# A change to a kernel

A Trainium2 kernel in raw Bass. Each change is traced through the code before it is run; then its result is given, and at the end why.

## The inputs

From the reference program:

~~~python
kernel_name = 'mk_perceiver_d1_seqx_r8_d314b1'
~~~

The reference program's inputs, by name, type and shape:

~~~text
x: float32 [16, 32, 512]
ctx_4096: float32 [16, 512, 512]
L0_xattn_x1_scale: float32 [1]
L0_xattn_x1_zp: float32 [1]
L0_xattn_x2_scale: float32 [1]
L0_xattn_x2_zp: float32 [1]
L0_attn_wq: float32 [512, 512]
L0_attn_bq: float32 [512]
L0_attn_wk: float32 [512, 512]
L0_attn_bk: float32 [512]
L0_attn_wv: float32 [512, 512]
L0_attn_bv: float32 [512]
L0_attn_wl: float32 [512, 512]
L0_attn_bl: float32 [512]
L0_ffn_A_w: float32 [512, 512]
L0_ffn_B_w: float32 [512, 512]
L0_ffn_Wq_w: float32 [16, 512]
L0_ffn_keys: float32 [64, 16]
~~~

## The kernel

This version passes the check below. Parts that the changes do not touch are left out, as marked.

~~~python
from contextlib import ExitStack
import concourse.bass as bass
from concourse import mybir
ALU = mybir.AluOpType
ACT = mybir.ActivationFunctionType
AX_X = mybir.AxisListType.X
F32 = mybir.dt.float32
BF16 = mybir.dt.bfloat16
F16 = mybir.dt.float16
U8 = mybir.dt.uint8
U32 = mybir.dt.uint32
P = 128
Q = 32
LN_EPS = 1e-5
CENTER = 128.0
NEG = -3.0e38
TOP_K = 16
S = Q // 2
CUT = 26
E_SCALE = 16384.0
SCALING = 2.0
RAW_SLOTS = 4
U8_SLOTS = 4
BF_SLOTS = 4
def view(ap, offset, dims):
    return bass.AP(ap.tensor, ap.offset + offset, [ap.ap[0]] + dims)
def build(nc, x, ctx, quant_in, biases_in, wqT, wkT, wvT, aT, bT, wrT, keysT, out):
    NB, L, D = x.shape
    TILES = NB * L // P
    BPT = P // L
    KC = D // P
    E, RD = keysT.shape[1], keysT.shape[0]
    RANK = aT.shape[1] // E
    H = 32
    HD = D // H
    LW = L + 1
    assert L == Q and H == Q and HD == 16 and ctx.shape == (NB, D, D)
    with ExitStack() as stack:
        def sb(name, shape, dt=F32):
            return stack.enter_context(nc.sbuf_tensor(name, shape, dt))
        def ps(name, shape, dt=F32):
            return stack.enter_context(nc.psum_tensor(name, shape, dt))
        def sem(name):
            return stack.enter_context(nc.semaphore(name))
# ... lines 45 to 75 left out
        sem_q1T_ready = sem("q1T_ready")
# ... lines 77 to 83 left out
        sem_x1_ready = sem("x1_ready")
# ... lines 85 to 88 left out
        sem_h2_ready = sem("h2_ready")
        sem_h2_transposed = sem("h2_transposed")
# ... lines 91 to 120 left out
        sem_ln3_mean = sem("ln3_mean")
        sem_ln3_eps = sem("ln3_eps")
        sem_ln3_rstd = sem("ln3_rstd")
        sem_ln3_shift = sem("ln3_shift")
        sem_h3_ready = sem("h3_ready")
        sem_h3_transposed = sem("h3_transposed")
        sem_h3T_ready = sem("h3T_ready")
# ... lines 128 to 130 left out
        sem_r_copied = sem("r_copied")
# ... lines 132 to 141 left out
        sem_z_gated = sem("z_gated")
        sem_zg_transposed = sem("zg_transposed")
        sem_zgT_ready = sem("zgT_ready")
        sem_out_done = sem("out_done")
        sem_y_ready = sem("y_ready")
        ctx_in = [sem(f"ctx_in{i}") for i in range(RAW_SLOTS)]
        def words(t):
            return t[:, :].bitcast(U32)
        wq, wk, wv, wa, wb = (sb(n, [P, KC, D]) for n in ("wq", "wk", "wv", "wa", "wb"))
# ... lines 151 to 153 left out
        ident = sb("ident", [P, P])
# ... lines 155 to 162 left out
        x_sb = sb("x_sb", [P, TILES, D])
# ... lines 164 to 177 left out
        h2 = sb("h2", [P, D])
# ... lines 179 to 199 left out
        h3 = sb("h3", [P, D])
        h3T = sb("h3T", [P, KC, P])
# ... lines 202 to 210 left out
        zg = sb("zg", [P, D])
        zgT = sb("zgT", [P, KC, P])
# ... lines 213 to 219 left out
        ps_t1 = ps("ps_t1", [P, 512])
        ps_t = [ps_t0, ps_t1]
        PW = 2 * BPT * LW
# ... lines 223 to 227 left out
        def centred(n):
            by_vector = sum(m <= n for m in vector_centres)
            return (sem_ctx_bf, by_vector) if n in vector_centres else (sem_ctx_bf_pool, n + 1 - by_vector)
        def product_bank(step, tile):
            return (ps_a, ps_b)[(5 * tile + step) % 2]
        block = stack.enter_context(nc.Block())
        @block.sync
        def _(sp):
            def load_ctx(n):
                if n >= RAW_SLOTS:
                    sp.wait_ge(sem_ctx_u8, n - RAW_SLOTS + 1)
                sp.dma_start(raw[:, n % RAW_SLOTS, :], ctx_dram[n]).then_inc(ctx_in[n % RAW_SLOTS], 16)
            sp.dma_start(x_sb[:, 0, :], x_dram[:, 0, :]).then_inc(sem_x_in, 16)
            for n in range(BPT):
                load_ctx(n)
            sp.dma_start(x_sb[:, 1:, :], x_dram[:, 1:, :]).then_inc(sem_x_rest_in, 16)
            sp.dma_start(wq[:, :, :], chunked(wqT)).then_inc(sem_wq_in, 16)
            sp.dma_start(biases[:, :, :], biases_in.partition_broadcast(P)).then_inc(sem_biases_in, 16)
            sp.dma_start(wk[:, :, :], chunked(wkT)).then_inc(sem_wk_in, 16)
            sp.dma_start(wv[:, :, :], chunked(wvT)).then_inc(sem_wv_in, 16)
            for n in range(BPT, BPT + 4):
                load_ctx(n)
            sp.dma_start(wr[:, :, :], chunked(wrT)).then_inc(sem_router_in, 16)
            sp.dma_start(keys[:, :], keysT).then_inc(sem_router_in, 16)
            sp.dma_start(wa[:, :, :], chunked(aT)).then_inc(sem_a_in, 16)
            sp.dma_start(wb[:, :, :], chunked(bT)).then_inc(sem_b_in, 16)
            for n in range(BPT + 4, NB):
                load_ctx(n)
            for t in range(TILES):
                sp.wait_ge(sem_y_ready, t + 1)
                sp.dma_start(out_dram[:, t, :], x_sb[:, t, :]).then_inc(sem_y_out, 16)
            sp.wait_ge(sem_y_out, 16 * TILES)
        @block.gpsimd
        def _(pool):
            nc.gpsimd.memset(ident[:, :], 0.0).then_inc(sem_identity_mask, 1)
            pool.wait_ge(sem_identity_mask, 1)
            nc.gpsimd.affine_select(out=ident[:, :], in_=ident[:, :], compare_op=ALU.not_equal, fill=1.0, base=0,
                                    pattern=[[-1, P]], channel_multiplier=1).then_inc(sem_identity, 1)
            nc.gpsimd.memset(minus_half[:, :], -0.5).then_inc(sem_identity_mask, 1)
            pool.wait_ge(sem_identity, 1)
            nc.gpsimd.tensor_copy(ident_bf[:, :], ident[:, :]).then_inc(sem_identity_bf, 1)
            pool.wait_ge(sem_identity_mask, 2)
            nc.gpsimd.memset(q1T[:, :, :, :, L:LW], 1.0).then_inc(sem_ones_q1, 1)
            def rsqrt(norm, t, mean_sem, eps_sem, rstd_sem):
                pool.wait_ge(mean_sem, t + 1)
                nc.gpsimd.tensor_scalar(var_eps[:, norm, t:t + 1], mean_var[:, norm, t, 1:2], LN_EPS, None,
                                        ALU.add).then_inc(eps_sem, 1)
                pool.wait_ge(eps_sem, t + 1)
                nc.gpsimd.tensor_tensor(rstd[:, norm, t:t + 1], var_eps[:, norm, t:t + 1], minus_half[:, :],
                                        ALU.pow).then_inc(rstd_sem, 1)
            def center_ctx(n):
                if n >= NB:
                    return
                pool.wait_ge(sem_ctx_u8, n + 1)
                if n >= BF_SLOTS:
                    pool.wait_ge(sem_stage1_done, n - BF_SLOTS + 1)
                nc.gpsimd.tensor_scalar(cbf[:, n % BF_SLOTS, :, :], cu8[:, n % U8_SLOTS, :], -CENTER, 1.0,
                                        ALU.add, ALU.mult).then_inc(sem_ctx_bf_pool, 1)
            def take_hi(t, src, hi, hi_sem, rest_sem):
                pool.wait_ge(hi_sem, t + 1)
                nc.gpsimd.tensor_tensor(src, src, hi, ALU.subtract).then_inc(rest_sem, 1)
            def make_lo(t, rest, mid, lo, rest_sem, mid_sem, lo_sem):
                pool.wait_ge(rest_sem, t + 1)
                pool.wait_ge(mid_sem, t + 1)
                nc.gpsimd.tensor_tensor(lo, rest, mid, ALU.subtract).then_inc(lo_sem, 1)
            def finish_norm_3(t):
                rsqrt(2, t, sem_ln3_mean, sem_ln3_eps, sem_ln3_rstd)
                pool.wait_ge(sem_ln3_rstd, t + 1)
                nc.gpsimd.tensor_scalar(ln3_shift[:, t:t + 1], mean_var[:, 2, t, 0:1], rstd[:, 2, t:t + 1], -1.0,
                                        ALU.mult, ALU.mult).then_inc(sem_ln3_shift, 1)
            def residual_2(t):
                pool.wait_ge(sem_o_recip, t + 1)
                pool.wait_ge(sem_v_diag, 2 * BPT * (t + 1))
                nc.gpsimd.tensor_tensor(attn[:, :].rearrange("p (h d) -> p h d", d=HD), oT[:, :, 0:HD],
                                        view(o_recip[:, :], 0, [[1, H], [0, HD]]), ALU.mult).then_inc(sem_o_scaled, 1)
                pool.wait_ge(sem_o_scaled, t + 1)
                nc.gpsimd.tensor_tensor(x_sb[:, t, :], attn[:, :], x_sb[:, t, :], ALU.add).then_inc(sem_x2_ready, 1)
            heads = lambda ap: ap.rearrange("p (h d) -> p h d", d=HD)
            rsqrt(0, 0, sem_ln1_mean, sem_ln1_eps, sem_ln1_rstd)
# ... lines 307 to 311 left out
                rsqrt(0, t, sem_ln1_mean, sem_ln1_eps, sem_ln1_rstd)
            half_heads = [[HD * H // 2, 2], [HD, H // 2], [1, HD]]
            for t in range(TILES + 1):
                if t < TILES:
                    take_hi(t, heads(q_sb[:, :]), view(q_pack[:, :], 0, [[2 * Q, H], [2, HD]]), sem_q_hi, sem_q_rest)
                if t == TILES:
                    finish_norm_3(t - 1)
                    break
                make_lo(t, heads(q_sb[:, :]), view(q_pack[:, :], Q, [[2 * Q, H], [2, HD]]),
                        view(q_pack[:, :], 1, [[2 * Q, H], [2, HD]]), sem_q_rest, sem_q_mid, sem_q_lo)
                if t >= 1:
                    finish_norm_3(t - 1)
                take_hi(t, heads(k_sb[:, :]), view(k_pack[:, :], 0, [[2 * Q, H], [2, HD]]), sem_k_hi, sem_k_rest)
                make_lo(t, view(k_sb[:, :], 0, half_heads), view(k_pack[:, :], 1, [[H * Q, 2], [2 * Q, H // 2], [2, HD]]),
                        view(k_pack_lo[:, :], 2 * HD, [[1, 2], [2 * Q, H // 2], [2, HD]]),
                        sem_k_rest, sem_k_mid, sem_k_lo)
                if t == 0:
                    center_ctx(BPT)
# ... lines 330 to 342 left out
        def _(act):
            def quantise_x(t):
                act.wait_ge(sem_ln1_done, t + 1)
                if t == 0:
                    act.wait_ge(sem_recip, 1)
                if t >= 2:
                    act.wait_ge(sem_q1_ready, t - 1)
                nc.scalar.activation(h1_u8[:, t % 2, :], h1[:, t % 2, :], ACT.Identity, bias=sc_in[:, 1:2],
                                     scale=sc_recip[:, 0:1]).then_inc(sem_x_u8, 1)
            def quantise_ctx(n):
                if n >= NB:
                    return
                act.wait_ge(ctx_in[n % RAW_SLOTS], 16 * (n // RAW_SLOTS + 1))
                if n >= U8_SLOTS:
                    act.wait_ge(*centred(n - U8_SLOTS))
                nc.scalar.activation(cu8[:, n % U8_SLOTS, :], raw[:, n % RAW_SLOTS, :], ACT.Identity,
                                     bias=sc_in[:, 3:4], scale=sc_recip[:, 2:3]).then_inc(sem_ctx_u8, 1)
            def copy_h2T(t):
                act.wait_ge(sem_h2_transposed, t + 1)
                if t >= 1:
                    act.wait_ge(sem_v_done, t)
                nc.scalar.copy(h2T[:, :, :], ps_t1[:, :]).then_inc(sem_h2T_ready, 1)
            def hi_q(t):
                act.wait_ge(sem_q_biased, t + 1)
                if t >= 1:
                    act.wait_ge(sem_qT_ready, t)
                nc.scalar.copy(view(q_pack[:, :], 0, [[2 * Q, H], [Q + 1, 2], [2, HD]]),
                               view(q_sb[:, :], 0, [[HD, H], [0, 2], [1, HD]])).then_inc(sem_q_hi, 1)
            def mid_q(t):
                act.wait_ge(sem_q_rest, t + 1)
                nc.scalar.copy(view(q_pack[:, :], Q, [[2 * Q, H], [2, HD]]),
                               view(q_sb[:, :], 0, [[HD, H], [1, HD]])).then_inc(sem_q_mid, 1)
            def hi_k(t):
                act.wait_ge(sem_k_biased, t + 1)
                if t >= 1:
                    act.wait_ge(sem_eT_ready, 2 * t)
                    act.wait_ge(sem_kT_ready, 2 * t)
                nc.scalar.copy(view(k_pack[:, :], 0, [[2 * Q, H], [Q, 2], [2, HD]]),
                               view(k_sb[:, :], 0, [[HD, H], [0, 2], [1, HD]])).then_inc(sem_k_hi, 1)
            def hi_k_again(t):
                act.wait_ge(sem_k_hi, t + 1)
                nc.scalar.copy(view(k_pack_lo[:, :], 0, [[1, 2], [2 * Q, H // 2], [2, HD]]),
                               view(k_pack[:, :], 0, [[H * Q, 2], [2 * Q, H // 2], [2, HD]])).then_inc(sem_k_hi_again, 1)
            def mid_k(t):
                act.wait_ge(sem_k_rest, t + 1)
                nc.scalar.copy(view(k_pack[:, :], 1, [[2 * Q, H], [Q, 2], [2, HD]]),
                               view(k_sb[:, :], 0, [[HD, H], [0, 2], [1, HD]])).then_inc(sem_k_mid, 1)
            def hi_v(t):
                act.wait_ge(sem_v_biased, t + 1)
                if t >= 1:
                    act.wait_ge(sem_v_diag, 2 * BPT * t)
                nc.scalar.copy(view(v_pack[:, :], 0, [[2, D]]), v_sb[:, :]).then_inc(sem_v_hi, 1)
            def mid_v(t):
                act.wait_ge(sem_v_rest, t + 1)
                nc.scalar.copy(view(v_pack[:, :], 1, [[2, D]]), v_sb[:, :]).then_inc(sem_v_mid, 1)
            def exp_scores(t, part):
                half = slice(S * part, S * (part + 1))
                act.wait_ge(sem_s_shifted, 2 * t + part + 1)
                nc.scalar.activation(probs[:, half, :], probs[:, half, :], ACT.Exp,
                                     scale=HD ** -0.5).then_inc(sem_s_exp, 1)
                act.wait_ge(sem_s_exp, 2 * t + part + 1)
                act.wait_ge(sem_kT_ready, 2 * (t + 1))
                nc.scalar.activation(e_pack.rearrange("p (i h w) -> p i h w", h=H, w=2)[:, half, :, 0],
                                     probs[:, half, :], ACT.Copy, scale=E_SCALE).then_inc(sem_e_hi, 1)
            def apply_norm_3(t):
                act.wait_ge(sem_ln3_shift, t + 1)
                if t >= 1:
                    act.wait_ge(sem_h3_transposed, t)
                nc.scalar.activation(h3[:, :], x_sb[:, t, :], ACT.Identity, bias=ln3_shift[:, t:t + 1],
                                     scale=rstd[:, 2, t:t + 1]).then_inc(sem_h3_ready, 1)
            def copy_h3T(t):
                act.wait_ge(sem_h3_transposed, t + 1)
                if t >= 1:
                    act.wait_ge(sem_z_done, t)
                nc.scalar.copy(h3T[:, :, :], ps_t1[:, :]).then_inc(sem_h3T_ready, 1)
            def copy_router_q(t):
                act.wait_ge(sem_router_q_done, t + 1)
                if t >= 1:
                    act.wait_ge(sem_router_done, t)
                nc.scalar.copy(router_qT[:, :], ps_t0[0:RD, 0:P]).then_inc(sem_router_q_ready, 1)
            def exp_gates(t):
                act.wait_ge(sem_r_masked, t + 1)
                act.wait_ge(sem_r_negmax, t + 1)
                if t >= 1:
                    act.wait_ge(sem_gate_ready, t)
                nc.scalar.activation(r_exp[:, :, :], r_scores[:, :, :], ACT.Exp,
                                     bias=r_negmax[:, 0:1]).then_inc(sem_r_exp, 1)
            def copy_zgT(t):
                act.wait_ge(sem_zg_transposed, t + 1)
                if t >= 1:
                    act.wait_ge(sem_out_done, t)
                nc.scalar.copy(zgT[:, :, :], ps_t1[:, :]).then_inc(sem_zgT_ready, 1)
            act.dma_start(sc_in[:, :], quant_in.partition_broadcast(P)).then_inc(sem_scalars_in, 16)
            quantise_x(0)
            for n in range(BPT):
                quantise_ctx(n)
            copy_h2T(0)
            for t in range(1, TILES):
                quantise_x(t)
            quantise_ctx(BPT)
            for t in range(TILES + 1):
# ... lines 444 to 446 left out
                if t < TILES:
                    hi_q(t)
                    if t == 0:
                        quantise_ctx(BPT + 1)
                    mid_q(t)
                    hi_k(t)
                if t >= 1:
                    apply_norm_3(t - 1)
                if t < TILES:
                    hi_k_again(t)
                if t >= 1:
                    copy_h3T(t - 1)
                if t < TILES:
# ... lines 460 to 463 left out
                if t == 0:
                    quantise_ctx(BPT + 3)
                else:
                    copy_router_q(t - 1)
                if t < TILES:
                    mid_v(t)
                if t >= 1:
                    exp_gates(t - 1)
                if t < TILES:
                    exp_scores(t, 0)
                if t >= 1 and t != TILES - 1:
                    copy_zgT(t - 1)
                if t < TILES:
                    exp_scores(t, 1)
                if t == TILES - 1:
                    copy_zgT(t - 1)
                if t < TILES:
                    if t == 0:
                        quantise_ctx(BPT * (t + 2))
                    quantise_ctx(BPT * (t + 2) + 1)
                    quantise_ctx(BPT * (t + 2) + 2)
                if t + 1 < TILES:
                    copy_h2T(t + 1)
        @block.vector
        def _(dve):
            def norm_stats(src, norm, t, stats_sem, mean_sem):
                nc.vector.bn_stats(stats[:, norm, t, :], src).then_inc(stats_sem, 1)
                dve.wait_ge(stats_sem, t + 1)
                nc.vector.bn_aggr(mean_var[:, norm, t, :], stats[:, norm, t, :]).then_inc(mean_sem, 1)
            def norm_apply(dst, src, norm, t, rstd_sem, done_sem):
                dve.wait_ge(rstd_sem, t + 1)
                nc.vector.tensor_scalar(dst, src, mean_var[:, norm, t, 0:1], rstd[:, norm, t:t + 1],
                                        ALU.subtract, ALU.mult).then_inc(done_sem, 1)
# ... lines 497 to 506 left out
            def center_q1(t):
                dve.wait_ge(sem_x_u8, t + 1)
                if t >= 2:
                    dve.wait_ge(sem_q1_transposed, t - 1)
                nc.vector.tensor_scalar(q1[:, t % 2, :], h1_u8[:, t % 2, :], CENTER, None, ALU.subtract, ALU.add,
                                        accum_out=q1_rowsum[:, t:t + 1]).then_inc(sem_q1_ready, 1)
            def copy_q1T(t):
                dve.wait_ge(sem_q1_transposed, t + 1)
                if t == 0:
                    dve.wait_ge(sem_ones_q1, 1)
                src = ps_t[t % 2][:, 0:D // 2].bitcast(BF16).rearrange("p (c b l) -> p c b l", c=KC, l=L)
                nc.vector.tensor_copy(q1T[:, t, :, :, 0:L], src).then_inc(sem_q1T_ready, 1)
            def center_ctx(n):
                if n >= NB:
                    return
                dve.wait_ge(sem_ctx_u8, n + 1)
                if n >= BF_SLOTS:
                    dve.wait_ge(sem_stage1_done, n - BF_SLOTS + 1)
                nc.vector.tensor_scalar(cbf[:, n % BF_SLOTS, :, :], cu8[:, n % U8_SLOTS, :], CENTER, None,
                                        ALU.subtract).then_inc(sem_ctx_bf, 1)
            def finish_product(t):
                dve.wait_ge(sem_stage1_done, BPT * (t + 1))
                ones_col = view(ps1[:, 0, :], L, [[512, 2], [LW, 2 * BPT]])
                nc.vector.tensor_scalar(colsum[:, :].rearrange("p (k g) -> p k g", k=2), ones_col, sc_off[:, 0:1],
                                        None, ALU.mult).then_inc(sem_colsum_scaled, 1)
                dve.wait_ge(sem_colsum_scaled, t + 1)
                if t >= 1:
                    dve.wait_ge(sem_y1_transposed, t)
                for k in range(2):
                    G = 2 * BPT
                    nc.vector.tensor_tensor(
                        y1T[:, 2 * k:2 * k + 2, :].rearrange("p c n -> p (c n)").rearrange("p (g l) -> p g l", l=L),
                        view(ps1[:, k, :], 0, [[LW, G], [1, L]]),
                        view(colsum[:, :], G * k, [[1, G], [0, L]]), ALU.add).then_inc(sem_y1_ready, 1)
            def residual_1(t):
                dve.wait_ge(sem_y1_transposed, t + 1)
                dve.wait_ge(sem_x_shifted, t + 1)
                nc.vector.scalar_tensor_tensor(out=x_sb[:, t, :], in0=ps_t0[:, :], scalar=sc_prod[:, 0:1],
                                               in1=x_sb[:, t, :], op0=ALU.mult, op1=ALU.add).then_inc(sem_x1_ready, 1)
                dve.wait_ge(sem_x1_ready, t + 1)
                norm_stats(x_sb[:, t, :], 1, t, sem_ln2_stats, sem_ln2_mean)
            def norm_2(t):
                if t >= 1:
                    dve.wait_ge(sem_h2_transposed, t)
                norm_apply(h2[:, :], x_sb[:, t, :], 1, t, sem_ln2_rstd, sem_h2_ready)
            def bias_q(t):
                dve.wait_ge(sem_q_done, t + 1)
                if t == 0:
                    dve.wait_ge(sem_biases_in, 16)
                if t >= 1:
                    dve.wait_ge(sem_q_lo, t)
                nc.vector.tensor_tensor(q_sb[:, :], product_bank(0, t)[:, :], biases[:, 0, :], ALU.add).then_inc(sem_q_biased, 1)
            def bias_k(t):
                dve.wait_ge(sem_k_done, t + 1)
                if t >= 1:
                    dve.wait_ge(sem_x2_ready, t)
                nc.vector.tensor_tensor(k_sb[:, :], product_bank(1, t)[:, :], biases[:, 1, :], ALU.add).then_inc(sem_k_biased, 1)
            def bias_v(t):
                dve.wait_ge(sem_v_done, t + 1)
                if t >= 1:
                    dve.wait_ge(sem_v_lo, t)
                nc.vector.tensor_tensor(v_sb[:, :], product_bank(2, t)[:, :], biases[:, 2, :], ALU.add).then_inc(sem_v_biased, 1)
            def transpose_q(t):
                dve.wait_ge(sem_q_mid, t + 1)
                dve.wait_ge(sem_q_lo, t + 1)
                if t >= 1:
                    dve.wait_ge(sem_context_done, t)
                nc.vector.transpose(words(qT).rearrange("p (i h) -> p h i", h=H),
                                    words(q_pack).rearrange("p (h r) -> p h r", r=Q)).then_inc(sem_qT_ready, 1)
            def place_q(t, quadrants):
                dve.wait_ge(sem_qT_ready, t + 1)
                if t == 0:
                    dve.wait_ge(sem_q_zeros, 1)
                if t >= 1:
                    dve.wait_ge(sem_scores_done, 2 * t)
                for j in quadrants:
                    rows = slice(Q * j, Q * j + Q)
                    nc.vector.tensor_copy(
                        words(qdiag).rearrange("p (i m) -> p i m", m=P)[rows, :, Q * j:Q * j + Q],
                        words(qT).rearrange("p (i h) -> p i h", h=H)[rows]).then_inc(sem_q_diag, 1)
            def spread_k(t):
                dve.wait_ge(sem_k_mid, t + 1)
                dve.wait_ge(sem_k_lo, t + 1)
                dve.wait_ge(sem_k_hi_again, t + 1)
                if t >= 1:
                    dve.wait_ge(sem_scores_done, 2 * t)
                nc.vector.transpose(words(kT).rearrange("p (i h) -> p h i", h=H),
                                    words(k_pack).rearrange("p (h r) -> p h r", r=Q)).then_inc(sem_kT_ready, 1)
                nc.vector.transpose(words(kT_lo).rearrange("p (i h) -> p h i", h=H // 2),
                                    words(k_pack_lo).rearrange("p (h r) -> p h r", r=Q)).then_inc(sem_kT_ready, 1)
            def transpose_v(t):
                dve.wait_ge(sem_v_mid, t + 1)
                dve.wait_ge(sem_k_lo, t + 1)
                nc.vector.transpose(vT.rearrange("p (i d) -> p d i", d=HD),
                                    words(v_pack).rearrange("p (h d) -> p d h", d=HD)).then_inc(sem_vT_ready, 1)
            def place_v(t):
                dve.wait_ge(sem_vT_ready, t + 1)
                if t == 0:
                    dve.wait_ge(sem_v_ones, BPT)
                if t >= 1:
                    dve.wait_ge(sem_context_done, t)
                for j in range(BPT):
                    rows = slice(Q * j, Q * j + Q)
                    nc.vector.tensor_copy(
                        words(vdiag).rearrange("p (i m) -> p i m", m=P)[rows, :, Q * j:Q * j + HD],
                        vT.rearrange("p (i d) -> p i d", d=HD)[rows]).then_inc(sem_v_diag, 1)
            def spread_v_lo(t):
                dve.wait_ge(sem_v_lo, t + 1)
                for j in range(BPT):
                    rows = slice(Q * j, Q * j + Q)
                    nc.vector.transpose(
                        words(vdiag_lo).rearrange("p (i m) -> p m i", m=P // 2)[rows, Q * j // 2:(Q * j + HD) // 2, :],
                        words(v_lo).rearrange("p (h d) -> p d h", d=HD // 2)[rows]).then_inc(sem_v_diag, 1)
            def softmax_shift(t, part):
                half = slice(S * part, S * (part + 1))
                dve.wait_ge(sem_scores_done, 2 * t + part + 1)
                nc.vector.tensor_reduce(s_max[:, half], ps_att[:, half, :], AX_X, ALU.max).then_inc(sem_s_max, 1)
                dve.wait_ge(sem_s_max, 2 * t + part + 1)
                nc.vector.tensor_tensor(probs[:, half, :], ps_att[:, half, :],
                                        view(s_max[:, :], S * part, [[1, S], [0, H]]),
                                        ALU.subtract).then_inc(sem_s_shifted, 1)
            def transpose_probs(t, part):
                dve.wait_ge(sem_e_hi, 2 * t + part + 1)
                values = slice(S * H * part, S * H * (part + 1))
                halves = e_pack.rearrange("p (n w) -> p n w", w=2)
                nc.vector.scalar_tensor_tensor(out=halves[:, values, 1],
                                               in0=probs[:, :, :].rearrange("p i h -> p (i h)")[:, values],
                                               scalar=E_SCALE, in1=halves[:, values, 0], op0=ALU.mult,
                                               op1=ALU.subtract).then_inc(sem_e_lo, 1)
                dve.wait_ge(sem_e_lo, 2 * t + part + 1)
                dve.wait_ge(sem_q_diag, BPT * (t + 1))
                nc.vector.transpose(words(qT)[:, values], words(k_pack)[:, values]).then_inc(sem_eT_ready, 1)
            def transpose_context(t):
                dve.wait_ge(sem_context_done, t + 1)
                nc.vector.transpose(oT[:, :, :], view(ps_att[:, 0, :], 0, [[1, H], [H, Q]])).then_inc(sem_oT_ready, 1)
                dve.wait_ge(sem_oT_ready, t + 1)
                nc.vector.reciprocal(o_recip[:, :], oT[:, :, HD]).then_inc(sem_o_recip, 1)
            def residual_2(t):
                dve.wait_ge(sem_o_recip, t + 1)
                nc.vector.tensor_tensor(attn[:, :].rearrange("p (h d) -> p h d", d=HD), oT[:, :, 0:HD],
                                        view(o_recip[:, :], 0, [[1, H], [0, HD]]), ALU.mult).then_inc(sem_o_scaled, 1)
                dve.wait_ge(sem_o_scaled, t + 1)
                nc.vector.tensor_tensor(x_sb[:, t, :], attn[:, :], x_sb[:, t, :], ALU.add).then_inc(sem_x2_ready, 1)
                dve.wait_ge(sem_x2_ready, t + 1)
            def norm_3(t):
                dve.wait_ge(sem_x2_ready, t + 1)
                norm_stats(x_sb[:, t, :], 2, t, sem_ln3_stats, sem_ln3_mean)
            def choose_experts(t):
                dve.wait_ge(sem_router_done, t + 1)
                if t >= 1:
                    dve.wait_ge(sem_r_exp, t)
                nc.vector.tensor_copy(r_scores[:, 0, :], ps_t0[:, 2 * P:2 * P + E]).then_inc(sem_r_copied, 1)
                dve.wait_ge(sem_r_copied, t + 1)
                nc.vector.max(r_top[:, 0, :], r_scores[:, 0, :]).then_inc(sem_r_top8, 1)
                dve.wait_ge(sem_r_top8, t + 1)
                nc.vector.match_replace(r_rest[:, :], r_top[:, 0, :], r_scores[:, 0, :], NEG).then_inc(sem_r_first8, 1)
                nc.vector.tensor_scalar(r_negmax[:, :], r_top[:, 0, 0:1], -1.0, None, ALU.mult).then_inc(sem_r_negmax, 1)
                dve.wait_ge(sem_r_first8, t + 1)
                nc.vector.max(r_top[:, 1, :], r_rest[:, :]).then_inc(sem_r_next8, 1)
                dve.wait_ge(sem_r_next8, t + 1)
                nc.vector.match_replace(r_scores[:, 1, :], r_top[:, 1, :], r_rest[:, :], NEG).then_inc(sem_r_masked, 1)
            def gates(t):
                dve.wait_ge(sem_r_exp, t + 1)
                nc.vector.tensor_tensor(gate[:, :], r_exp[:, 0, :], r_exp[:, 1, :], ALU.subtract)\
                    .then_inc(sem_gate_ready, 1)
                dve.wait_ge(sem_gate_ready, t + 1)
                nc.vector.tensor_reduce(gate_sum[:, :], gate[:, :], AX_X, ALU.add).then_inc(sem_gate_sum, 1)
                dve.wait_ge(sem_gate_sum, t + 1)
                nc.vector.reciprocal(gate_recip[:, :], gate_sum[:, :]).then_inc(sem_gate_recip, 1)
            def gate_z(t):
                dve.wait_ge(sem_z_done, t + 1)
                if t >= 1:
                    dve.wait_ge(sem_zg_transposed, t)
                nc.vector.scalar_tensor_tensor(
                    out=zg[:, :].rearrange("p (e r) -> p e r", e=E),
                    in0=product_bank(3, t + 1)[:, :].rearrange("p (e r) -> p e r", e=E), scalar=SCALING, in1=view(gate[:, :], 0, [[1, E], [0, RANK]]), op0=ALU.mult,
                    op1=ALU.mult).then_inc(sem_z_gated, 1)
            def residual_3(t):
                dve.wait_ge(sem_out_done, t + 1)
                dve.wait_ge(sem_gate_recip, t + 1)
                nc.vector.scalar_tensor_tensor(out=x_sb[:, t, :], in0=product_bank(4, t + 1)[:, :], scalar=gate_recip[:, 0:1],
                                               in1=x_sb[:, t, :], op0=ALU.mult, op1=ALU.add).then_inc(sem_y_ready, 1)
            def norm_1(t):
                if t >= 2:
                    dve.wait_ge(sem_x_u8, t - 1)
                norm_apply(h1[:, t % 2, :], x_sb[:, t, :], 0, t, sem_ln1_rstd, sem_ln1_done)
            def shift_x(t):
                dve.wait_ge(sem_q1_ready, t + 1)
                if t == 0:
                    dve.wait_ge(sem_consts, 4)
                nc.vector.tensor_scalar(row_term[:, t:t + 1], q1_rowsum[:, t:t + 1], sc_base[:, 0:1], sc_row[:, 0:1],
                                        ALU.add, ALU.mult).then_inc(sem_row_scale, 1)
                dve.wait_ge(sem_row_scale, t + 1)
                nc.vector.tensor_scalar(x_sb[:, t, :], x_sb[:, t, :], row_term[:, t:t + 1], None,
                                        ALU.add).then_inc(sem_x_shifted, 1)
# ... lines 702 to 727 left out
            for t in range(TILES + 1):
# ... lines 729 to 739 left out
                        copy_q1T(3)
                    transpose_q(t)
                    place_q(t, (0, 1))
                    bias_v(t)
                    place_q(t, (2, 3))
                    spread_k(t)
                if t >= 1:
                    choose_experts(t - 1)
                if t < TILES:
                    transpose_v(t)
                if 1 <= t and t != TILES - 1:
                    gates(t - 1)
                    gate_z(t - 1)
                if t == 0:
                    center_ctx(BPT + 2)
                    for u in range(1, TILES):
                        shift_x(u)
                if t < TILES:
                    softmax_shift(t, 0)
                    place_v(t)
                    softmax_shift(t, 1)
                if t + 1 < TILES:
                    finish_product(t + 1)
                if t < TILES:
                    spread_v_lo(t)
                    transpose_probs(t, 0)
                if t + 1 < TILES:
                    residual_1(t + 1)
                if t < TILES:
                    transpose_probs(t, 1)
                if t + 1 < TILES:
                    norm_2(t + 1)
                if t == TILES - 1:
                    gates(t - 1)
                    gate_z(t - 1)
                elif t >= 1:
                    residual_3(t - 1)
                if t < TILES:
                    transpose_context(t)
                if t == TILES - 1:
                    residual_2(t)
                    norm_stats(x_sb[:, t, :], 2, t, sem_ln3_stats, sem_ln3_mean)
                    residual_3(t - 1)
        @block.tensor
        def _(pe):
            def transpose_q1(t):
                pe.wait_ge(sem_q1_ready, t + 1)
                if t == 0:
                    pe.wait_ge(sem_identity_bf, 1)
                if t == 1:
                    pe.wait_ge(sem_h2T_ready, 1)
                if t == 2:
                    pe.wait_ge(sem_x1_ready, 1)
                if t == 3:
                    pe.wait_ge(sem_q1T_ready, 2)
                dst = ps_t[t % 2][:, 0:D // 2].bitcast(BF16)
                for c in range(KC):
                    last = nc.tensor.transpose(dst[:, c * P:(c + 1) * P], q1[:, t % 2, c::KC], ident_bf[:, :])
                last.then_inc(sem_q1_transposed, 1)
            def product(t):
                pe.wait_ge(sem_q1T_ready, t + 1)
                if t >= 1:
                    pe.wait_ge(sem_y1_ready, 2 * t)
                for b in range(BPT):
                    n = BPT * t + b
                    pe.wait_ge(*centred(n))
                    for m in range(KC):
                        col = (m % 2) * BPT * LW + b * LW
                        for c in range(KC):
                            last = nc.tensor.matmul(ps1[:, m // 2, col:col + LW],
                                                    cbf[:, n % BF_SLOTS, c, m * P:(m + 1) * P],
                                                    q1T[:, t, c, b, :], start=(c == 0), stop=(c == KC - 1))
                    last.then_inc(sem_stage1_done, 1)
            def transpose_y1(t):
                pe.wait_ge(sem_y1_ready, 2 * (t + 1))
                if t == 0:
                    pe.wait_ge(sem_identity, 1)
                    pe.wait_ge(sem_q1T_ready, 1)
                if t == 1:
                    pe.wait_ge(sem_q1T_ready, TILES)
                if t >= 2:
                    pe.wait_ge(sem_r_copied, t - 1)
                for c in range(KC):
                    last = nc.tensor.transpose(ps_t0[:, c * P:(c + 1) * P], y1T[:, c, :], ident[:, :])
                last.then_inc(sem_y1_transposed, 1)
            def transpose_rows(src, ready, done, t):
                pe.wait_ge(ready, t + 1)
                for c in range(KC):
                    last = nc.tensor.transpose(ps_t1[:, c * P:(c + 1) * P], src[:, c * P:(c + 1) * P], ident[:, :])
                last.then_inc(done, 1)
            def project(dst, aT, w, done, chunks=range(KC)):
                for c in chunks:
                    last = nc.tensor.matmul(dst[:, :], aT[:, c, :], w[:, c, :], start=(c == 0), stop=(c == KC - 1))
                if c == KC - 1:
                    last.then_inc(done, 1)
            def qkv(t):
                pe.wait_ge(sem_h2T_ready, t + 1)
                if t == 0:
                    pe.wait_ge(sem_wq_in, 16)
                if t >= 2:
                    pe.wait_ge(sem_z_gated, t - 1)
                project(product_bank(0, t), h2T, wq, sem_q_done)
                if t == 0:
                    transpose_q1(1)
                    transpose_q1(2)
                if t == 0:
                    pe.wait_ge(sem_wk_in, 16)
                if t >= 2:
                    pe.wait_ge(sem_y_ready, t - 1)
                project(product_bank(1, t), h2T, wk, sem_k_done)
                if t == 0:
                    transpose_q1(3)
                if t == 0:
                    pe.wait_ge(sem_wv_in, 16)
                pe.wait_ge(sem_q_biased, t + 1)
                project(product_bank(2, t), h2T, wv, sem_v_done, range(0, KC - 1))
                if t >= 1:
                    transpose_rows(h3, sem_h3_ready, sem_h3_transposed, t - 1)
                project(product_bank(2, t), h2T, wv, sem_v_done, range(KC - 1, KC))
            def router_q(t):
                pe.wait_ge(sem_h3T_ready, t + 1)
                if t == 0:
                    pe.wait_ge(sem_router_in, 32)
                pe.wait_ge(sem_x1_ready, min(t + 2, TILES))
                if t >= 1:
                    pe.wait_ge(sem_r_copied, t)
                for c in range(KC):
                    last = nc.tensor.matmul(ps_t0[0:RD, 0:P], wr[:, c, :], h3T[:, c, :], start=(c == 0),
                                            stop=(c == KC - 1))
                last.then_inc(sem_router_q_done, 1)
            def router_scores(t):
                pe.wait_ge(sem_router_q_ready, t + 1)
                nc.tensor.matmul(ps_t0[:, 2 * P:2 * P + E], router_qT[:, :], keys[:, :], start=True,
                                 stop=True).then_inc(sem_router_done, 1)
            def scores(t):
                pe.wait_ge(sem_q_diag, BPT * (t + 1))
# ... lines 876 to 878 left out
                for i in range(Q):
# ... lines 880 to 886 left out
                    if (i + 1) % S == 0:
                        last.then_inc(sem_scores_done, 1)
            def context(t, first, end):
                if first == 0:
                    pe.wait_ge(sem_v_diag, 2 * BPT * (t + 1))
                e_halves = eT.rearrange("p (i h w) -> p i h w", h=H, w=2)
                for i in range(first, end):
                    if i % S == 0:
                        pe.wait_ge(sem_eT_ready, 2 * t + i // S + 1)
                    e_hi, e_lo = e_halves[:, i, :, 0], e_halves[:, i, :, 1]
                    v_hi = view(vdiag[:, :], 2 * P * i, [[2, P]])
                    v_mid = view(vdiag[:, :], 2 * P * i + 1, [[2, P]])
                    nc.tensor.matmul(ps_att[:, i, :], v_hi, e_hi, start=True, stop=False)
                    nc.tensor.matmul(ps_att[:, i, :], v_hi, e_lo, start=False, stop=False)
                    nc.tensor.matmul(ps_att[:, i, :], v_mid, e_hi, start=False, stop=False)
                    nc.tensor.matmul(ps_att[:, i, :], v_mid, e_lo, start=False, stop=False)
                    last = nc.tensor.matmul(ps_att[:, i, :], vdiag_lo[:, P * i:P * (i + 1)], e_hi, start=False,
                                            stop=True)
                if end == Q:
                    last.then_inc(sem_context_done, 1)
            def bottleneck(t):
                router_q(t)
                if t == 0:
                    pe.wait_ge(sem_a_in, 16)
                if t + 1 < TILES:
                    pe.wait_ge(sem_k_biased, t + 2)
                else:
                    pe.wait_ge(sem_y_ready, t)
                project(product_bank(3, t + 1), h3T, wa, sem_z_done, range(0, 1))
                router_scores(t)
                project(product_bank(3, t + 1), h3T, wa, sem_z_done, range(1, KC))
            def output(t):
                pe.wait_ge(sem_zgT_ready, t + 1)
                if t == 0:
                    pe.wait_ge(sem_b_in, 16)
                if t + 1 < TILES:
                    pe.wait_ge(sem_v_biased, t + 2)
                project(product_bank(4, t + 1), zgT, wb, sem_out_done)
            transpose_q1(0)
            product(0)
            transpose_y1(0)
            transpose_rows(h2, sem_h2_ready, sem_h2_transposed, 0)
            for t in range(TILES + 1):
                if t < TILES:
                    qkv(t)
                else:
                    pe.wait_ge(sem_zgT_ready, t - 1)
                    transpose_rows(h3, sem_h3_ready, sem_h3_transposed, t - 1)
                if t >= 1:
                    bottleneck(t - 1)
                if t < TILES:
                    scores(t)
                if t + 1 < TILES:
                    product(t + 1)
                if t >= 1 and t != TILES - 1:
                    pe.wait_ge(sem_h3T_ready, t)
                    transpose_rows(zg, sem_z_gated, sem_zg_transposed, t - 1)
                    output(t - 1)
                if t + 1 < TILES:
                    transpose_y1(t + 1)
                if t < TILES:
                    context(t, 0, CUT)
                if t + 1 < TILES:
                    if t >= 1:
                        pe.wait_ge(sem_zgT_ready, t)
                    else:
                        pe.wait_ge(sem_q1T_ready, TILES)
                    transpose_rows(h2, sem_h2_ready, sem_h2_transposed, t + 1)
                elif t < TILES:
                    pe.wait_ge(sem_h3T_ready, t)
                    transpose_rows(zg, sem_z_gated, sem_zg_transposed, t - 1)
                if t < TILES:
                    context(t, CUT, Q)
                if t == TILES - 1:
                    output(t - 1)
_PLAIN = ["x", "ctx_4096"]
_QUANT = ["L0_xattn_x1_scale", "L0_xattn_x1_zp", "L0_xattn_x2_scale", "L0_xattn_x2_zp"]
_BIASES = ["L0_attn_bq", "L0_attn_bk", "L0_attn_bv"]
_TRANSPOSED = ["L0_attn_wq", "L0_attn_wk", "L0_attn_wv", "L0_ffn_A_w", "L0_ffn_B_w", "L0_ffn_Wq_w", "L0_ffn_keys"]
def kernel(**inputs):
# ... lines 967 to 976 left out
    for name, a in laid:
        a = _np.ascontiguousarray(a)
        arrays[f"in_{name}_dram"] = a
        args.append(nc.dram_tensor(f"in_{name}_dram", a.shape, _mybir.dt.from_np(a.dtype), kind="ExternalInput").ap())
    out = nc.dram_tensor("out_0_dram", inputs["x"].shape, _mybir.dt.float32, kind="ExternalOutput").ap()
# ... lines 982 to 985 left out
~~~

## The check

Each version is built for the chip and then run in the instruction-level simulator with its race detector on. The run must end, and the outputs must be finite and agree with the reference within bounds. A version can fail by a data race, a semaphore race, a deadlock, NaN or inf, wrong values, a read of memory that it has not written, or a refusal by the build. The simulator fills memory that was never written with NaN and refuses most reads of bytes that still belong to an earlier tile.

## Change 1, to the kernel above

~~~diff
--- before.py
+++ after.py
@@ -315,12 +315,12 @@
                 if t < TILES:
                     take_hi(t, heads(q_sb[:, :]), view(q_pack[:, :], 0, [[2 * Q, H], [2, HD]]), sem_q_hi, sem_q_rest)
                 if t == TILES:
+                    rsqrt(2, t - 1, sem_ln3_mean, sem_ln3_eps, sem_ln3_rstd)
+                    break
+                if t >= 1:
                     finish_norm_3(t - 1)
-                    break
                 make_lo(t, heads(q_sb[:, :]), view(q_pack[:, :], Q, [[2 * Q, H], [2, HD]]),
                         view(q_pack[:, :], 1, [[2 * Q, H], [2, HD]]), sem_q_rest, sem_q_mid, sem_q_lo)
-                if t >= 1:
-                    finish_norm_3(t - 1)
                 take_hi(t, heads(k_sb[:, :]), view(k_pack[:, :], 0, [[2 * Q, H], [2, HD]]), sem_k_hi, sem_k_rest)
                 make_lo(t, view(k_sb[:, :], 0, half_heads), view(k_pack[:, :], 1, [[H * Q, 2], [2 * Q, H // 2], [2, HD]]),
                         view(k_pack_lo[:, :], 2 * HD, [[1, 2], [2 * Q, H // 2], [2, HD]]),
@@ -407,14 +407,17 @@
             def apply_norm_3(t):
                 act.wait_ge(sem_ln3_shift, t + 1)
                 if t >= 1:
-                    act.wait_ge(sem_h3_transposed, t)
+                    act.wait_ge(sem_h3_transposed, 2 * t)
                 nc.scalar.activation(h3[:, :], x_sb[:, t, :], ACT.Identity, bias=ln3_shift[:, t:t + 1],
                                      scale=rstd[:, 2, t:t + 1]).then_inc(sem_h3_ready, 1)
+            def copy_half(dst, half):
+                return nc.scalar.copy(dst[:, KC // 2 * half:KC // 2 * (half + 1), :], ps_t[half][:, 0:D // 2])
             def copy_h3T(t):
-                act.wait_ge(sem_h3_transposed, t + 1)
                 if t >= 1:
                     act.wait_ge(sem_z_done, t)
-                nc.scalar.copy(h3T[:, :, :], ps_t1[:, :]).then_inc(sem_h3T_ready, 1)
+                for half in range(2):
+                    act.wait_ge(sem_h3_transposed, 2 * t + half + 1)
+                    copy_half(h3T, half).then_inc(sem_h3T_ready, 1)
             def copy_router_q(t):
                 act.wait_ge(sem_router_q_done, t + 1)
                 if t >= 1:
@@ -428,10 +431,11 @@
                 nc.scalar.activation(r_exp[:, :, :], r_scores[:, :, :], ACT.Exp,
                                      bias=r_negmax[:, 0:1]).then_inc(sem_r_exp, 1)
             def copy_zgT(t):
-                act.wait_ge(sem_zg_transposed, t + 1)
                 if t >= 1:
                     act.wait_ge(sem_out_done, t)
-                nc.scalar.copy(zgT[:, :, :], ps_t1[:, :]).then_inc(sem_zgT_ready, 1)
+                for half in range(2):
+                    act.wait_ge(sem_zg_transposed, 2 * t + half + 1)
+                    copy_half(zgT, half).then_inc(sem_zgT_ready, 1)
             act.dma_start(sc_in[:, :], quant_in.partition_broadcast(P)).then_inc(sem_scalars_in, 16)
             quantise_x(0)
             for n in range(BPT):
@@ -450,7 +454,7 @@
                         quantise_ctx(BPT + 1)
                     mid_q(t)
                     hi_k(t)
-                if t >= 1:
+                if 1 <= t < TILES:
                     apply_norm_3(t - 1)
                 if t < TILES:
                     hi_k_again(t)
@@ -467,7 +471,7 @@
                     copy_router_q(t - 1)
                 if t < TILES:
                     mid_v(t)
-                if t >= 1:
+                if t >= 1 and t != TILES - 1:
                     exp_gates(t - 1)
                 if t < TILES:
                     exp_scores(t, 0)
@@ -476,6 +480,7 @@
                 if t < TILES:
                     exp_scores(t, 1)
                 if t == TILES - 1:
+                    exp_gates(t - 1)
                     copy_zgT(t - 1)
                 if t < TILES:
                     if t == 0:
@@ -676,7 +681,7 @@
             def gate_z(t):
                 dve.wait_ge(sem_z_done, t + 1)
                 if t >= 1:
-                    dve.wait_ge(sem_zg_transposed, t)
+                    dve.wait_ge(sem_zg_transposed, 2 * t)
                 nc.vector.scalar_tensor_tensor(
                     out=zg[:, :].rearrange("p (e r) -> p e r", e=E),
                     in0=product_bank(3, t + 1)[:, :].rearrange("p (e r) -> p e r", e=E), scalar=SCALING, in1=view(gate[:, :], 0, [[1, E], [0, RANK]]), op0=ALU.mult,
@@ -743,21 +748,21 @@
                     bias_v(t)
                     place_q(t, (2, 3))
                     spread_k(t)
-                if t >= 1:
+                if 1 <= t and t != TILES - 1:
                     choose_experts(t - 1)
+                if t == 0:
+                    center_ctx(BPT + 2)
                 if t < TILES:
                     transpose_v(t)
                 if 1 <= t and t != TILES - 1:
                     gates(t - 1)
                     gate_z(t - 1)
-                if t == 0:
-                    center_ctx(BPT + 2)
-                    for u in range(1, TILES):
-                        shift_x(u)
                 if t < TILES:
                     softmax_shift(t, 0)
                     place_v(t)
                     softmax_shift(t, 1)
+                if t == 0:
+                    shift_x(1)
                 if t + 1 < TILES:
                     finish_product(t + 1)
                 if t < TILES:
@@ -769,7 +774,11 @@
                     transpose_probs(t, 1)
                 if t + 1 < TILES:
                     norm_2(t + 1)
+                if t == 0:
+                    for u in range(2, TILES):
+                        shift_x(u)
                 if t == TILES - 1:
+                    choose_experts(t - 1)
                     gates(t - 1)
                     gate_z(t - 1)
                 elif t >= 1:
@@ -780,6 +789,8 @@
                     residual_2(t)
                     norm_stats(x_sb[:, t, :], 2, t, sem_ln3_stats, sem_ln3_mean)
                     residual_3(t - 1)
+                    dve.wait_ge(sem_h3_transposed, 2 * t)
+                    norm_apply(h3[:, :], x_sb[:, t, :], 2, t, sem_ln3_rstd, sem_h3_ready)
         @block.tensor
         def _(pe):
             def transpose_q1(t):
@@ -822,11 +833,30 @@
                 for c in range(KC):
                     last = nc.tensor.transpose(ps_t0[:, c * P:(c + 1) * P], y1T[:, c, :], ident[:, :])
                 last.then_inc(sem_y1_transposed, 1)
-            def transpose_rows(src, ready, done, t):
+            def transpose_h2(t):
+                pe.wait_ge(sem_h2_ready, t + 1)
+                for c in range(KC):
+                    last = nc.tensor.transpose(ps_t1[:, c * P:(c + 1) * P], h2[:, c * P:(c + 1) * P], ident[:, :])
+                last.then_inc(sem_h2_transposed, 1)
+            def transpose_halves(src, ready, done, t):
                 pe.wait_ge(ready, t + 1)
-                for c in range(KC):
-                    last = nc.tensor.transpose(ps_t1[:, c * P:(c + 1) * P], src[:, c * P:(c + 1) * P], ident[:, :])
-                last.then_inc(done, 1)
+                for half in range(2):
+                    for c in range(KC // 2):
+                        channels = slice((KC // 2 * half + c) * P, (KC // 2 * half + c + 1) * P)
+                        last = nc.tensor.transpose(ps_t[half][:, c * P:(c + 1) * P], src[:, channels], ident[:, :])
+                    last.then_inc(done, 1)
+            def transpose_h3(t):
+                pe.wait_ge(sem_x1_ready, min(t + 2, TILES))
+                if t == 0:
+                    pe.wait_ge(sem_q1T_ready, TILES)
+                else:
+                    pe.wait_ge(sem_r_copied, t)
+                    pe.wait_ge(sem_zgT_ready, 2 * t)
+                transpose_halves(h3, sem_h3_ready, sem_h3_transposed, t)
+            def transpose_zg(t):
+                pe.wait_ge(sem_r_copied, t + 1)
+                pe.wait_ge(sem_h3T_ready, 2 * (t + 1))
+                transpose_halves(zg, sem_z_gated, sem_zg_transposed, t)
             def project(dst, aT, w, done, chunks=range(KC)):
                 for c in chunks:
                     last = nc.tensor.matmul(dst[:, :], aT[:, c, :], w[:, c, :], start=(c == 0), stop=(c == KC - 1))
@@ -854,16 +884,14 @@
                 pe.wait_ge(sem_q_biased, t + 1)
                 project(product_bank(2, t), h2T, wv, sem_v_done, range(0, KC - 1))
                 if t >= 1:
-                    transpose_rows(h3, sem_h3_ready, sem_h3_transposed, t - 1)
+                    transpose_h3(t - 1)
                 project(product_bank(2, t), h2T, wv, sem_v_done, range(KC - 1, KC))
             def router_q(t):
-                pe.wait_ge(sem_h3T_ready, t + 1)
                 if t == 0:
                     pe.wait_ge(sem_router_in, 32)
-                pe.wait_ge(sem_x1_ready, min(t + 2, TILES))
-                if t >= 1:
-                    pe.wait_ge(sem_r_copied, t)
                 for c in range(KC):
+                    if c % (KC // 2) == 0:
+                        pe.wait_ge(sem_h3T_ready, 2 * t + 2 * c // KC + 1)
                     last = nc.tensor.matmul(ps_t0[0:RD, 0:P], wr[:, c, :], h3T[:, c, :], start=(c == 0),
                                             stop=(c == KC - 1))
                 last.then_inc(sem_router_q_done, 1)
@@ -916,22 +944,23 @@
                 router_scores(t)
                 project(product_bank(3, t + 1), h3T, wa, sem_z_done, range(1, KC))
             def output(t):
-                pe.wait_ge(sem_zgT_ready, t + 1)
+                pe.wait_ge(sem_zgT_ready, 2 * t + 1)
                 if t == 0:
                     pe.wait_ge(sem_b_in, 16)
                 if t + 1 < TILES:
                     pe.wait_ge(sem_v_biased, t + 2)
-                project(product_bank(4, t + 1), zgT, wb, sem_out_done)
+                project(product_bank(4, t + 1), zgT, wb, sem_out_done, range(0, KC // 2))
+                pe.wait_ge(sem_zgT_ready, 2 * t + 2)
+                project(product_bank(4, t + 1), zgT, wb, sem_out_done, range(KC // 2, KC))
             transpose_q1(0)
             product(0)
             transpose_y1(0)
-            transpose_rows(h2, sem_h2_ready, sem_h2_transposed, 0)
+            transpose_h2(0)
             for t in range(TILES + 1):
                 if t < TILES:
                     qkv(t)
                 else:
-                    pe.wait_ge(sem_zgT_ready, t - 1)
-                    transpose_rows(h3, sem_h3_ready, sem_h3_transposed, t - 1)
+                    transpose_h3(t - 1)
                 if t >= 1:
                     bottleneck(t - 1)
                 if t < TILES:
@@ -939,8 +968,7 @@
                 if t + 1 < TILES:
                     product(t + 1)
                 if t >= 1 and t != TILES - 1:
-                    pe.wait_ge(sem_h3T_ready, t)
-                    transpose_rows(zg, sem_z_gated, sem_zg_transposed, t - 1)
+                    transpose_zg(t - 1)
                     output(t - 1)
                 if t + 1 < TILES:
                     transpose_y1(t + 1)
@@ -948,13 +976,12 @@
                     context(t, 0, CUT)
                 if t + 1 < TILES:
                     if t >= 1:
-                        pe.wait_ge(sem_zgT_ready, t)
+                        pe.wait_ge(sem_zgT_ready, 2 * t)
                     else:
                         pe.wait_ge(sem_q1T_ready, TILES)
-                    transpose_rows(h2, sem_h2_ready, sem_h2_transposed, t + 1)
+                    transpose_h2(t + 1)
                 elif t < TILES:
-                    pe.wait_ge(sem_h3T_ready, t)
-                    transpose_rows(zg, sem_z_gated, sem_zg_transposed, t - 1)
+                    transpose_zg(t - 1)
                 if t < TILES:
                     context(t, CUT, Q)
                 if t == TILES - 1:
~~~

### Trace

1. Diff in order.
- Pool loop: `finish_norm_3(t - 1)` moves ahead of the q `make_lo`; at t=TILES only `rsqrt(2, ...)` remains.
- ACT: `apply_norm_3` waits 2t; new `copy_half`; `copy_h3T` and `copy_zgT` copy two halves from ps_t0 and ps_t1, two increments each; `apply_norm_3` is dropped at t=TILES; `exp_gates` at t=TILES-1 moves after `exp_scores(t, 1)`.
- DVE: `gate_z` waits 2t; `choose_experts` at t=TILES-1 moves late; `center_ctx(BPT + 2)` moves up; `shift_x(1)` and `shift_x(2..)` move down; the last `norm_apply` into h3 is added.
- PE: `transpose_h2`, `transpose_halves`, `transpose_h3`, `transpose_zg` replace `transpose_rows`; `router_q` drops two waits and waits per half; `output` is split; loop waits are doubled.

2. Sizes. HD=16, H=32 give D=512 and KC=4; L=32 gives BPT=4. `copy_q1T(3)` and `transpose_q1(3)` fit TILES=4. Each ps_t tile is [P,512] fp32, one 2 KiB bank; ps_t0's declaration is left out, but `residual_1` reads it as [P,512].

3. Shapes. `copy_half` writes `dst[:, 2*half:2*half+2, :]`, 256 contiguous elements, from `ps_t[half][:, 0:256]`. Half 0 transposes channels 0..255 into ps_t0 columns 0..255 and half 1 channels 256..511 into ps_t1, so chunk c of h3T still holds channels c*128. The operands are ACT from PSUM to SBUF, legal.

4. Does the half-0 h3 transpose overwrite live ps_t0? For u=0 (in `qkv(1)`): `sem_x1_ready` >= 2 means `residual_1(1)` has read y1, and `sem_q1T_ready` >= 4 closes the q1 copies. For u=1: x1 >= 3, r_copied >= 1 (`choose_experts(0)` has read the scores, hence the router copy before it), zgT_ready >= 2 (both zg(0) halves copied). For u=3: x1 >= 4, r_copied >= 3, zgT >= 6. On ps_t1 the earlier tile is h2(t), and `qkv(t)` begins with `sem_h2T_ready` >= t+1; at t=4 it is zg(2), covered by zgT >= 6. All readers are covered.

5. `router_q` lost x1_ready and r_copied. The same PE queue now meets both in `transpose_h3` first, since `bottleneck(t-1)` follows. Its own write to ps_t0 starts after h3T_ready >= 2t+1 (c=0), so ACT has finished reading ps_t0's h3 half; at c=2, 2*2//4=1 gives 2t+2. While ACT reads ps_t1, PE writes ps_t0: different banks. For t=3 the values are 7 and 8, reached by `copy_h3T(3)`.

6. `transpose_zg(u)` waits r_copied u+1 (scores read out of ps_t0) and h3T_ready 2(u+1) (ps_t1 free). Afterwards `transpose_y1(t+1)` writes ps_t0: at t=1, `output(0)` stands before it and waits zgT 1 and then 2, so half 0 is copied. `transpose_h2(t+1)` waits zgT 2t, thus both halves. At t=3 no y1 or h2 follows; `transpose_h3(3)` waits 6. No bank is overwritten early.

7. The split `output`: range(0,2) starts at c==0 and increments nothing; range(2,4) ends at c==3, stop, one out_done. Only a wait lies between, so the group stays whole. `copy_zgT(t)` waits out_done t before overwriting zgT, and `copy_h3T(t)` waits z_done t.

8. The last h3 comes from DVE. Can `sem_h3_ready` be met by the wrong increment? ACT increments for tiles 0..2, DVE for tile 3. DVE first waits `sem_h3_transposed` 6, which PE reaches only after its waits 1, 2, 3 on h3_ready. The fourth increment is therefore ordered after all three ACT ones, and the h3 overwrite after PE's reads. The same wait orders the WAW against ACT.

9. Are that instruction's inputs visible? The Trainium skill's VectorE page says DRAIN does not make a same-engine read-after-write safe. Here `residual_2(3)` ends with `dve.wait_ge(sem_x2_ready, t + 1)`, covering x_sb, and `norm_apply` waits `sem_ln3_rstd` 4, which Pool gives after waiting ln3_mean 4, which `bn_aggr` raises. Its formula is (x-mean)*rstd, equal to the removed activation. No one needs ln3_shift 4: ACT's guard is `1 <= t < TILES`. `residual_3(3)` writes x_sb[:,3] later on DVE, behind out_done 4.

10. Pool order: could `finish_norm_3(t-1)` before `make_lo` block? It needs ln3_mean t from `norm_3(t-1)`. That call is not among the printed loop lines from `transpose_q(t)` onward, so its place is in the left-out head of the iteration (partly left out). `transpose_q` is the printed wait for q_lo t+1, and `bias_q(t)` asks only q_lo t. x2_ready comes from Pool's previous trip. Nothing shown makes norm_3(t-1) need this trip's q_lo.

11. Late choose at t=3. DVE: `transpose_probs(3, 1)` needs e_hi 8, which ACT's `exp_scores(3, 1)` supplies before `exp_gates(2)`. Then `choose_experts(2)` needs router_done 3, issued by PE in `bottleneck(2)` before `scores(3)`. ACT's `exp_gates(2)` gets r_masked 3, then DVE gates, `gate_z(2)`, z_gated 3, PE `transpose_zg(2)`, ACT `copy_zgT(2)`, PE `context(3, 26, 32)`, `output(2)`. PE's `context(3, 0, 26)` needs eT_ready 8, given before choose. No cycle. In between, PE does not write ps_t0, so the delayed scores read is intact.

12. t=4: `transpose_h3(3)` follows `output(2)`; DVE's h3 write follows `residual_3(2)`, whose out_done 3 PE already issued. `bottleneck(3)` waits y_ready 3, then `choose_experts(3)`, `gates(3)`, `gate_z(3)` (zg_transposed 6), `copy_zgT(3)`, `output(3)`, `residual_3(3)`. It terminates.

13. `shift_x(1)` precedes `residual_1(1)`, which waits x_shifted 2; `shift_x(2)`, `(3)` finish in trip 0, and `residual_1(2)` is in trip 1. Counts keep order 1, 2, 3, and row_scale is waited per call.

14. `center_ctx(6)` ahead of `transpose_v(0)` waits ctx_u8 7 and stage1_done 3. `quantise_ctx(6)` is left out, but it must lie before the printed `quantise_ctx(BPT + 3)`, which precedes `mid_v(0)` on ACT; nothing printed before it depends on `transpose_v`. Product(0) already gives stage1_done 4.

15. Doubled counts: printed waits on h3_transposed, zg_transposed, h3T_ready and zgT_ready are all rescaled (2t, 2t+1, 2t+2); no printed wait kept a single count. h2 semaphores keep one per tile.

16. Forecast: no fault follows from the printed lines. The riskiest access is the half-0 write into shared ps_t0, closed by x1_ready, r_copied and zgT_ready in `transpose_h3` and r_copied in `transpose_zg`; next is DVE's h3 write, closed by `sem_h3_transposed` 6. The version is expected to pass.

Verdict before the run: it passes the check (chance of passing: 87 in 100).

### Result

The version passed the check.

## Why change 1 passed

A near version failed with a data race:

~~~text
PsumBankConflict: PSUM bank conflict (core 0): Activation READ(ps_t1) and the earlier PE WRITE(ps_t1) both use PSUM bank 7, partitions 0-31, and nothing orders them: the earlier instruction is PE instruction #443 and engine Activation is only synchronized with PE instructions through #441.
Prior Instruction I-1521 :  PE Matmult out=[dt.float32@ps_t1_set+384:[[512, 128], [1, 128]]] in=[dt.float32@ident_set:[[128, 128], [1, 128]], dt.float32@h3_set+384:[[512, 128], [1, 128]]] start_tensor_calc=True stop_tensor_calc=True is_transpose=True tile_size=(128, 128) tile_position=(0, 0)  update:S[h3_transposed]++1
[cut]
~~~

From that version to this one (the hunks that bear on the fault; 4 others are left out):

~~~diff
--- before.py
+++ after.py
@@ -412,6 +412,5 @@
                                      scale=rstd[:, 2, t:t + 1]).then_inc(sem_h3_ready, 1)
             def copy_half(dst, half):
-                return nc.scalar.copy(dst[:, KC // 2 * half:KC // 2 * (half + 1), :],
-                                      ps_t1[:, D // 2 * half:D // 2 * (half + 1)])
+                return nc.scalar.copy(dst[:, KC // 2 * half:KC // 2 * (half + 1), :], ps_t[half][:, 0:D // 2])
             def copy_h3T(t):
                 if t >= 1:
@@ -835,11 +834,28 @@
                     last = nc.tensor.transpose(ps_t0[:, c * P:(c + 1) * P], y1T[:, c, :], ident[:, :])
                 last.then_inc(sem_y1_transposed, 1)
-            def transpose_rows(src, ready, done, t, halves=True):
+            def transpose_h2(t):
+                pe.wait_ge(sem_h2_ready, t + 1)
+                for c in range(KC):
+                    last = nc.tensor.transpose(ps_t1[:, c * P:(c + 1) * P], h2[:, c * P:(c + 1) * P], ident[:, :])
+                last.then_inc(sem_h2_transposed, 1)
+            def transpose_halves(src, ready, done, t):
                 pe.wait_ge(ready, t + 1)
-                for c in range(KC):
-                    last = nc.tensor.transpose(ps_t1[:, c * P:(c + 1) * P], src[:, c * P:(c + 1) * P], ident[:, :])
-                    if halves and c == KC // 2 - 1:
-                        last.then_inc(done, 1)
-                last.then_inc(done, 1)
+                for half in range(2):
+                    for c in range(KC // 2):
+                        channels = slice((KC // 2 * half + c) * P, (KC // 2 * half + c + 1) * P)
+                        last = nc.tensor.transpose(ps_t[half][:, c * P:(c + 1) * P], src[:, channels], ident[:, :])
+                    last.then_inc(done, 1)
+            def transpose_h3(t):
+                pe.wait_ge(sem_x1_ready, min(t + 2, TILES))
+                if t == 0:
+                    pe.wait_ge(sem_q1T_ready, TILES)
+                else:
+                    pe.wait_ge(sem_r_copied, t)
+                    pe.wait_ge(sem_zgT_ready, 2 * t)
+                transpose_halves(h3, sem_h3_ready, sem_h3_transposed, t)
+            def transpose_zg(t):
+                pe.wait_ge(sem_r_copied, t + 1)
+                pe.wait_ge(sem_h3T_ready, 2 * (t + 1))
+                transpose_halves(zg, sem_z_gated, sem_zg_transposed, t)
             def project(dst, aT, w, done, chunks=range(KC)):
                 for c in chunks:
~~~

The half-wise handoff could most easily break at its first half. PE raises `sem_h3_transposed` after chunk 1 and goes on writing chunks 2 and 3, while Activation may already copy chunks 0 and 1.

This version stays right because `ps_t[half][:, c * P:(c + 1) * P]` puts half 0 in ps_t0 and half 1 in ps_t1, and `copy_half` reads `ps_t[half][:, 0:D // 2]`. Each bank has its own increment after its last write.

In the near version both halves lay in ps_t1. The message names a PE write at `ps_t1_set+384`, which is chunk 3, instruction #443. Activation was synchronized only through #441, two transposes earlier, which fits the increment at `c == KC // 2 - 1`. The columns were disjoint, but the bank and partitions were the same. The rule is in the message (same bank, nothing orders them) and in the Trainium skill's PSUM page: collisions go by bank and quadrant, disjoint columns included.

The kernel before the change incremented once, after all four chunks. The zg copy had the same form in the near version, so the same conflict there is likely; the message shows only h3.

Sharing ps_t0 is why `transpose_h3` waits on `sem_x1_ready` and both `transpose_h3` and `transpose_zg` wait on `sem_r_copied`; dropping one is not run.

On a chip. No chip run of this version is shown, and a pass in the simulator leaves that open.

The trace in hindsight. The forecast was right. Steps 3 to 6 carry it: step 3 places the halves in ps_t0 and ps_t1, and steps 4 to 6 close the reuse of ps_t0. 

One gap: no step states the overlap that the near version failed on, Activation copying half 0 while PE transposes half 1. Step 5 makes the different-banks argument only for `router_q`, and step 16 ranks ps_t0 reuse as the riskiest access.

Step 10 rested on the unprinted place of `norm_3` and Pool's `residual_2`, step 14 on the unprinted `quantise_ctx(6)`. The pass settles both orders for the simulator: no deadlock.

To carry over. When a PSUM handoff from PE to Activation is split so that the first part is read before the last is written, and nothing orders that read and the later write, check that the parts lie in different banks; disjoint columns of one bank and quadrant still conflict.
